# Reordered start-up schedule: modulation, weight-fold and first projection steps, with ada PSUM bank reassignment and a wait before the squares

A Trainium2 kernel in raw Bass, reviewed for correctness before it was run.

## The reference

~~~python
import numpy as np
import jax
import jax.numpy as jnp
def _softmax(x, axis=-1):
    return jax.nn.softmax(x, axis=axis)
def _gelu(x):
    return jax.nn.gelu(x, approximate=True)
def _silu(x):
    return jax.nn.silu(x)
def _sigmoid(x):
    return jax.nn.sigmoid(x)
def _layernorm(x, axis=-1, eps=1e-05):
    m = jnp.mean(x, axis=axis, keepdims=True)
    v = jnp.var(x, axis=axis, keepdims=True)
    return (x - m) / jnp.sqrt(v + eps)
def _scatter_add(tgt, idx, src, axis=0):
    return tgt.at[idx].add(src)
def _segment_sum(src, seg, n):
    return jax.ops.segment_sum(src, seg, n)
kernel_name = 'mk_cond_resid_d1_seqx_r4_689616'
def setup_inputs(seed: int=0):
    np.random.seed(seed)
    _w = jnp.asarray
    def _rec_inputs():
        import jax
        import jax.numpy as jnp
        _rk = jax.random.key(seed)
        x = -5.13e-06 + 0.01765 * jax.random.normal(jax.random.fold_in(_rk, 1), (2, 1024, 256), jnp.float32)
        _lenS = 1024 - jax.random.randint(jax.random.fold_in(_rk, 7), (2,), 0, max(1, 1024 // 4) + 1, jnp.int32)
        _lenS2 = 1024 - jax.random.randint(jax.random.fold_in(_rk, 8), (2,), 0, max(1, 1024 // 4) + 1, jnp.int32)
        cond_1024 = 0.0061147 + 1.02565 * jax.random.normal(jax.random.fold_in(_rk, 11), (2, 256), jnp.float32)
        return (x, cond_1024)
    x, cond_1024 = _rec_inputs()
    def _L0_cond_setup():
        import math
        import jax, jax.numpy as jnp
        import numpy as np
        EPS = 1e-07
        MAX_TANH_ARG = 1.0 - 1e-05
        def _norm(x):
            return jnp.sqrt(jnp.sum(x * x, axis=-1, keepdims=True)).clip(EPS)
        def logmap0(x):
            n = _norm(x)
            return jnp.arctanh(jnp.clip(n, EPS, MAX_TANH_ARG)) * x / n
        def expmap0(v):
            n = _norm(v)
            return jnp.tanh(n) * v / n
        def mobius_add(x, y):
            x2 = jnp.sum(x * x, -1, keepdims=True)
            y2 = jnp.sum(y * y, -1, keepdims=True)
            xy = jnp.sum(x * y, -1, keepdims=True)
            num = (1 + 2 * xy + y2) * x + (1 - x2) * y
            den = (1 + 2 * xy + x2 * y2).clip(EPS)
            return num / den
        def plin(x, w, b):
            return expmap0(logmap0(x) @ w + b)
        def layer_norm(x, eps=1e-06):
            m = x.mean(-1, keepdims=True)
            v = ((x - m) ** 2).mean(-1, keepdims=True)
            return (x - m) / jnp.sqrt(v + eps)
        def _beta(a, b):
            return math.exp(math.lgamma(a) + math.lgamma(b) - math.lgamma(a + b))
        D, H, FF = (256, 16, 1024)
        HD = D // H
        BETA_N = _beta(D / 2, 0.5)
        BETA_H = _beta(HD / 2, 0.5)
        def _to_heads(p):
            B, S, _ = p.shape
            t = logmap0(p).reshape(B, S, H, HD) * (BETA_H / BETA_N)
            return expmap0(jnp.transpose(t, (0, 2, 1, 3)))
        def _from_heads(ph):
            B, _, S, _ = ph.shape
            t = logmap0(ph) * (BETA_N / BETA_H)
            t = jnp.transpose(t, (0, 2, 1, 3)).reshape(B, S, D)
            return expmap0(t)
        key = jax.random.key(seed)
        ks = jax.random.split(key, 20)
        B, S = (4, 256)
        x = expmap0(0.02 * jax.random.normal(ks[0], (B, S, D), jnp.float32))
        t_emb = jax.random.normal(ks[1], (B, 1, D), jnp.float32)
        g = lambda k, sh: 0.02 * jax.random.normal(k, sh, jnp.float32)
        return {'x': x, 't_emb': t_emb, 'w_q': g(ks[2], (D, D)), 'b_q': jnp.zeros((D,), jnp.float32), 'w_k': g(ks[3], (D, D)), 'b_k': jnp.zeros((D,), jnp.float32), 'w_v': g(ks[4], (D, D)), 'b_v': jnp.zeros((D,), jnp.float32), 'w_o': g(ks[5], (D, D)), 'b_o': jnp.zeros((D,), jnp.float32), 'w_f1': g(ks[6], (D, FF)), 'b_f1': jnp.zeros((FF,), jnp.float32), 'w_f2': g(ks[7], (FF, D)), 'b_f2': jnp.zeros((D,), jnp.float32), 'w_ada': g(ks[8], (D, 6 * D)), 'b_ada': jnp.zeros((6 * D,), jnp.float32)}
    _L0_cond_all = _L0_cond_setup()
    _L0_cond_in = {k: v for k, v in _L0_cond_all.items() if k in ('w_q', 'b_q', 'w_k', 'b_k', 'w_v', 'b_v', 'w_o', 'b_o', 'w_f1', 'b_f1', 'w_f2', 'b_f2', 'w_ada', 'b_ada')}
    del _L0_cond_all
    return {'x': x, 'cond_1024': cond_1024, 'L0_cond_w_q': _L0_cond_in['w_q'], 'L0_cond_b_q': _L0_cond_in['b_q'], 'L0_cond_w_k': _L0_cond_in['w_k'], 'L0_cond_b_k': _L0_cond_in['b_k'], 'L0_cond_w_v': _L0_cond_in['w_v'], 'L0_cond_b_v': _L0_cond_in['b_v'], 'L0_cond_w_o': _L0_cond_in['w_o'], 'L0_cond_b_o': _L0_cond_in['b_o'], 'L0_cond_w_f1': _L0_cond_in['w_f1'], 'L0_cond_b_f1': _L0_cond_in['b_f1'], 'L0_cond_w_f2': _L0_cond_in['w_f2'], 'L0_cond_b_f2': _L0_cond_in['b_f2'], 'L0_cond_w_ada': _L0_cond_in['w_ada'], 'L0_cond_b_ada': _L0_cond_in['b_ada']}
def reference(x, cond_1024, L0_cond_w_q, L0_cond_b_q, L0_cond_w_k, L0_cond_b_k, L0_cond_w_v, L0_cond_b_v, L0_cond_w_o, L0_cond_b_o, L0_cond_w_f1, L0_cond_b_f1, L0_cond_w_f2, L0_cond_b_f2, L0_cond_w_ada, L0_cond_b_ada):
    import jax
    import jax.numpy as jnp
    def _L0_cond_ref(x, t_emb, w_q, b_q, w_k, b_k, w_v, b_v, w_o, b_o, w_f1, b_f1, w_f2, b_f2, w_ada, b_ada):
        import math
        import jax, jax.numpy as jnp
        import numpy as np
        EPS = 1e-07
        MAX_TANH_ARG = 1.0 - 1e-05
        def _norm(x):
            return jnp.sqrt(jnp.sum(x * x, axis=-1, keepdims=True)).clip(EPS)
        def logmap0(x):
            n = _norm(x)
            return jnp.arctanh(jnp.clip(n, EPS, MAX_TANH_ARG)) * x / n
        def expmap0(v):
            n = _norm(v)
            return jnp.tanh(n) * v / n
        def mobius_add(x, y):
            x2 = jnp.sum(x * x, -1, keepdims=True)
            y2 = jnp.sum(y * y, -1, keepdims=True)
            xy = jnp.sum(x * y, -1, keepdims=True)
            num = (1 + 2 * xy + y2) * x + (1 - x2) * y
            den = (1 + 2 * xy + x2 * y2).clip(EPS)
            return num / den
        def plin(x, w, b):
            return expmap0(logmap0(x) @ w + b)
        def layer_norm(x, eps=1e-06):
            m = x.mean(-1, keepdims=True)
            v = ((x - m) ** 2).mean(-1, keepdims=True)
            return (x - m) / jnp.sqrt(v + eps)
        def _beta(a, b):
            return math.exp(math.lgamma(a) + math.lgamma(b) - math.lgamma(a + b))
        D, H, FF = (256, 16, 1024)
        HD = D // H
        BETA_N = _beta(D / 2, 0.5)
        BETA_H = _beta(HD / 2, 0.5)
        def _to_heads(p):
            B, S, _ = p.shape
            t = logmap0(p).reshape(B, S, H, HD) * (BETA_H / BETA_N)
            return expmap0(jnp.transpose(t, (0, 2, 1, 3)))
        def _from_heads(ph):
            B, _, S, _ = ph.shape
            t = logmap0(ph) * (BETA_N / BETA_H)
            t = jnp.transpose(t, (0, 2, 1, 3)).reshape(B, S, D)
            return expmap0(t)
        ada = t_emb @ w_ada + b_ada
        sh_msa, sc_msa, g_msa, sh_mlp, sc_mlp, g_mlp = jnp.split(ada, 6, axis=-1)
        residual = x
        xn = layer_norm(logmap0(x))
        xm = expmap0(xn * (1 + sc_msa) + sh_msa)
        q = _to_heads(plin(xm, w_q, b_q))
        k = _to_heads(plin(xm, w_k, b_k))
        v = _to_heads(plin(xm, w_v, b_v))
        qt, kt, vt = (logmap0(q), logmap0(k), logmap0(v))
        scores = jnp.einsum('bhqd,bhkd->bhqk', qt, kt) / math.sqrt(HD)
        attn = jax.nn.softmax(scores, axis=-1)
        out_h = expmap0(jnp.einsum('bhqk,bhkd->bhqd', attn, vt))
        attn_out = plin(_from_heads(out_h), w_o, b_o)
        attn_t = g_msa * logmap0(attn_out)
        x = mobius_add(residual, expmap0(attn_t))
        residual = x
        xn = layer_norm(logmap0(x))
        xm = expmap0(xn * (1 + sc_mlp) + sh_mlp)
        ff = plin(plin(xm, w_f1, b_f1), w_f2, b_f2)
        ff_t = g_mlp * logmap0(ff)
        return mobius_add(residual, expmap0(ff_t))
    x = x + _L0_cond_ref(x, cond_1024[:, None, :], L0_cond_w_q, L0_cond_b_q, L0_cond_w_k, L0_cond_b_k, L0_cond_w_v, L0_cond_b_v, L0_cond_w_o, L0_cond_b_o, L0_cond_w_f1, L0_cond_b_f1, L0_cond_w_f2, L0_cond_b_f2, L0_cond_w_ada, L0_cond_b_ada)
    return x
_drawn_inputs = setup_inputs
def setup_inputs(seed=0):
    import zlib
    import numpy as np
    out = dict(_drawn_inputs(seed))
    spreads = {'L0_cond_b_q': (0.0, 0.8),
     'L0_cond_b_k': (0.0, 0.8),
     'L0_cond_b_v': (0.0, 0.1),
     'L0_cond_b_o': (0.0, 0.1),
     'L0_cond_b_f1': (0.0, 0.1),
     'L0_cond_b_f2': (0.0, 0.1),
     'L0_cond_b_ada': (0.0, 0.1)}
    factors = {'L0_cond_w_q': 8.0, 'L0_cond_w_k': 8.0}
    for name, (base, spread) in spreads.items():
        noise = np.random.default_rng([zlib.crc32(name.encode()), seed]).standard_normal(out[name].shape)
        drawn = base * np.exp(spread * noise) if base else spread * noise
        out[name] = jnp.asarray(drawn.astype(out[name].dtype))
    for name, factor in factors.items():
        out[name] = (out[name] * factor).astype(out[name].dtype)
    return out
~~~

## The kernel before

This version passed the check below.

Parts that the change does not touch are left out, as marked.

~~~python
import math
from contextlib import ExitStack
import numpy as np
import concourse.bass as bass
from concourse import mybir
F32 = mybir.dt.float32
F16 = mybir.dt.float16
I32 = mybir.dt.int32
ALU = mybir.AluOpType
ACT = mybir.ActivationFunctionType
AX_X = mybir.AxisListType.X
P = 128
B, S, D, H, FF = 2, 1024, 256, 16, 1024
HD = D // H
KD = D // P
KF = FF // P
TILES = B * S // P
TB = TILES // B
CH = 2
HG = 4
RING = 3
QW = 512
GROUPS = B * (S // QW) * (H // HG)
KT = S // P
KTU = 2
UNITS = GROUPS * KT * KTU
UT = QW // P
LAYER_UNITS = TILES // UT
EPS = 1e-7
EPS2 = EPS * EPS
MAX_TANH = float(np.float32(1.0 - 1e-5))
A = math.atanh(MAX_TANH)
def _beta(a, b):
    return math.exp(math.lgamma(a) + math.lgamma(b) - math.lgamma(a + b))
C = _beta(HD / 2, 0.5) / _beta(D / 2, 0.5)
assert C * C > H and A * A / math.sqrt(HD) < 60
SH1, SC1, G1, SH2, SC2, G2 = range(6)
def _atanh_series():
    w = (0.5 - 0.5 * np.cos(np.pi * (np.arange(2000) + 0.5) / 2000)) / 9
    fit = np.polynomial.chebyshev.Chebyshev.fit(w, np.arctanh(np.sqrt(w)) / np.sqrt(w), 4)
    return [float(c) for c in fit.convert(kind=np.polynomial.Polynomial).coef]
ATANH = _atanh_series()
def group(g):
    n = H // HG
    return g // (2 * n), g // n % 2, g % n
def key_tile_order():
    first = [(g, kt) for part in (range(0, 4), range(4, 6), range(6, KT)) for g in range(2) for kt in part]
    return first + [(g, kt) for g in range(2, GROUPS) for kt in range(KT)]
ORDER = key_tile_order()
LAST = [ORDER.index((g, KT - 1)) for g in range(GROUPS)]
STAGES = [(g, *part) for part in ((0, 4), (4, 6), (6, KT)) for g in range(2)] + \
    [(g, 0, KT) for g in range(2, GROUPS)]
def timeline():
    fill = {}
    def put(unit, *jobs):
        for job in jobs:
            fill.setdefault(int(unit), []).append(job)
    out = [("ada", 0), ("ada_add", 0)] + [("ada", i) for i in range(1, 6)] + [("x_rstd", 0), ("u_all", 0)]
    out += [("uT", 0), ("za", 0), ("zv", 0), ("zb", 0)] + [("ada_add", i) for i in range(1, 6)]
    out += [("split", 0), ("parts", 0)]
    out += [("foldT", i) for i in range(4)]
    out += [("uT", 1), ("za", 1), ("zv", 1), ("zb", 1), ("foldF", 0), ("qkT", 0), ("qkT", 1)]
    out += [("split", 1), ("parts", 1), ("foldF", 1), ("foldB", 0)]
    out += [("uT", 2), ("za", 2), ("zv", 2), ("zb", 2), ("qkT", 2), ("qkT", 3)]
    out += [("stage", 0), ("stage", 1), ("sums_zero", 0)]
    put(0, ("split", 2))
    put(4, ("parts", 2))
    put(6, ("uT", 3))
    put(7, ("za", 3))
    put(8, ("zv", 3))
    put(9, ("zb", 3))
    put(10, ("qkT", 4))
    put(11, ("qkT", 5), ("stage", 2), ("stage", 3))
    put(12, ("split", 3))
    put(14, ("parts", 3))
    put(21, ("qkT", 6))
    put(22, ("qkT", 7), ("stage", 4), ("stage", 5))
    put(23, ("x_stats", 1))
    put(25, ("x_norm", 1))
    put(29, ("x_rstd", 1))
    for c, n in zip(range(TB // CH, TILES // CH), PROJ_AT):
        for kind, later in PROJ_STEPS:
            put(n + later, (kind, c))
        put(n + QKT_STEPS[0], ("qkT", 2 * c))
        put(n + QKT_STEPS[1], ("qkT", 2 * c + 1))
    def layers(v, n, d):
        for kind, later in LAYER_STEPS:
            m = {"oT": 2, "y": 2, "u2T": 2, "ff": UT}.get(kind, 1)
            for i in range(m):
                put(n + (later + i * (2 if kind == "ff" else 1)) * d, (kind, m * v + i))
    for v, n in enumerate(LAYERS_AT):
        layers(v, n, LAYERS_PACE)
    layers(LAYER_UNITS - 1, UNITS + 8, 1)
    for n in range(UNITS):
        out.append(("exp", n))
        if n % KTU == KTU - 1 and n >= 2 * KTU - 1:
            out.append(("sums", n // KTU - 1))
        for g in range(GROUPS):
            if n == KTU * LAST[g] + 5:
                out.append(("acc", g))
            if n == KTU * LAST[g] + 8:
                out.append(("accT", g))
            if g >= 2 and n == KTU * LAST[g - 2] + 4:
                out.append(("stage", STAGES.index((g, 0, KT))))
        out += fill.pop(n, [])
    out += [("sums", UNITS // KTU - 1), ("acc", GROUPS - 1), ("accT", GROUPS - 1)]
    for n in sorted(fill):
        out += fill[n]
    return out
PROJ_AT = (31, 54, 77, 100)
PROJ_STEPS = (("u", 0), ("u_sq", 2), ("uT", 4), ("za", 6), ("zv", 8), ("zb", 9), ("split", 11), ("parts", 14))
QKT_STEPS = (20, 22)
LAYER_STEPS = (("oT", 0), ("y", 2), ("gy", 4), ("mid", 7), ("mid_tanh", 9), ("x1", 10), ("x1_norm", 14),
               ("x1_rstd", 18), ("u2", 21), ("u2_norm", 24), ("u2T", 24), ("ff", 26), ("end", 33), ("end_y", 36),
               ("end_norm", 39), ("end_tanh", 42))
LAYERS_AT = (74, 138, 202)
LAYERS_PACE = 1.2
TIMELINE = timeline()
SCORES, SUMS = 2, 6
def bank_of(kind, n):
    early = n < 2 if kind == "zb" else n < 4
    return {
        "ada": lambda: SUMS + 1 if n == 0 else SCORES + n - 1, "uT": lambda: 0, "za": lambda: 1, "zv": lambda: 0,
        "zb": lambda: SUMS + 1 if early else 1, "foldT": lambda: SUMS, "foldF": lambda: SUMS,
        "foldB": lambda: SUMS, "qT": lambda: SCORES + 2 * (n % 2) if early else 0,
        "kT": lambda: SCORES + 1 + 2 * (n % 2) if early else 1, "accT": lambda: n % 2,
        "oT": lambda: n % 2, "y": lambda: n % 2, "u2T": lambda: n % 2, "ff": lambda: n % 2,
    }[kind]()
TOKEN_STEPS = ("x_rstd", "u_all", "u_sq", "x1_rstd", "mid", "mid_tanh", "u2_norm", "end", "end_norm", "end_tanh")
def uses_of_banks():
    at, count = {}, [0] * 8
    for kind, n in TIMELINE:
        keys = {"qkT": ("kT", "qT")}.get(kind, (kind,))
        if kind in ("ada", "uT", "za", "zv", "zb", "foldT", "foldF", "foldB", "qkT", "accT", "oT", "y", "u2T", "ff"):
            for key in keys:
                bank = bank_of(key, n)
                at[key, n] = (bank, count[bank])
                count[bank] += 1
    return at, count
BANK_USE, BANK_USES = uses_of_banks()
def build(nc, x, cond_t, w_ada, b_ada, w_qkv, b_qkv, w_o, b_o, w_f1, b_f1, b_f1_cols, w_f2, b_f2, out):
    with ExitStack() as ctx:
        def sb(name, shape, dt=F32):
            return ctx.enter_context(nc.sbuf_tensor(name, shape, dt))
        def sem(name):
            return ctx.enter_context(nc.semaphore(name))
        x_sb = sb("x_sb", [P, TILES, D])
        qT = sb("qT", [P, B, H // 2, S], F16)
        kT = sb("kT", [P, B, H // 2, S], F16)
        kz = sb("kz", [P, 2, HG, S], F16)
        v1 = sb("v1", [P, TILES, H, HD + 1])
        probs = sb("probs", [P, RING, HG, QW])
        attn0 = sb("attn0", [P, TB, D])
        accT = sb("accT", [P, QW])
        wo_sb = sb("wo_sb", [P, KD, D])
        fg = sb("fg", [P, KD, 2 * D])
        fg_row = sb("fg_row", [P, 2 * D])
        wqkv_sb = sb("wqkv_sb", [P, KD, 3 * D])
        bqkv_sb = sb("bqkv_sb", [P, 3 * D])
        bo_sb = sb("bo_sb", [P, D])
        b2_sb = sb("b2_sb", [P, D])
        mods = sb("mods", [P, B, 6, D])
        identf = sb("identf", [P, P])
        ident = sb("ident", [P, P], F16)
        proj = sb("proj", [P, 4608])
        lay = sb("lay", [P, 2, UT, D])
        small = sb("small", [P, 696])
        u_two = proj[:, 0:512].rearrange("p (t d) -> p t d", t=CH)
        uT = proj[:, 512:1024].rearrange("p (t k m) -> p t k m", t=CH, k=KD)
        z = proj[:, 1024:2560].rearrange("p (t n) -> p t n", t=CH)
        sq = proj[:, 2560:4096].rearrange("p (t n) -> p t n", t=CH)
        q_parts = proj[:, 2560:3584].bitcast(F16).rearrange("p (h s e) -> p h s e", s=4, e=HD)
        k_parts = proj[:, 3584:4608].bitcast(F16).rearrange("p (h s e) -> p h s e", s=4, e=HD)
        q_used = qT[:].bitcast(F32)[:, 0, :, 0:D]
        y_sb, x1 = q_used[:, 0:UT], q_used[:, UT:2 * UT]
        u2 = lay[:, 0]
        tT = lay[:, 1].rearrange("p t (k m) -> p t k m", k=KD)
        gz = lay[:, 1]
        pr = probs[:].rearrange("p r h q -> p (r h q)")
        w2w1 = pr[:, 0:4096].rearrange("p (f n) -> p f n", f=KF)
        b1_sb = pr[:, 4096:4096 + FF]
        ada_sb = qT[:, 1].rearrange("p h s -> p (h s)").bitcast(F32)[:, 0:3072].rearrange("p (k n) -> p k n", k=KD)
        k_later = kT[:, 1].rearrange("p h s -> p (h s)").bitcast(F32)
        u_batch = k_later[:, 0:TB * D].rearrange("p (t d) -> p t d", d=D)
        bada_sb = k_later[:, TB * D:TB * D + 6 * D]
        w1_sb = attn0[:].rearrange("p t d -> p (t d)").rearrange("p (k n) -> p k n", k=KD)
        attn1 = kT[:, 0].rearrange("p h s -> p (h s)").bitcast(F32)[:, 0:TB * D].rearrange("p (t d) -> p t d", d=D)
        attn = [attn0[:], attn1]
        dump = mods[:, 0, SH1:SC1 + 1]
        def u_of(c):
            return u_batch[:, CH * c:CH * (c + 1)] if CH * c < TB else u_two
        at = [0]
        def cols(n):
            at[0] += n
            return small[:, at[0] - n:at[0]]
        stats = cols(2 * TILES).rearrange("p (t s) -> p t s", s=2)
        x_n2, x_rstd, b1_n2 = cols(TILES), cols(TILES), cols(1)
        cols(1)
        cond_sb = cols(KD * B).rearrange("p (k b) -> p k b", k=KD)
# ... lines 200 to 211 left out
        wk_ps = ctx.enter_context(nc.psum_tensor("wk_ps", [P, 2, 512], F32))
        sc_ps = ctx.enter_context(nc.psum_tensor("sc_ps", [P, 2, 2, QW], F32))
        acc_ps = ctx.enter_context(nc.psum_tensor("acc_ps", [P, 2, QW], F32))
# ... lines 215 to 249 left out
        block = ctx.enter_context(nc.Block())
        def full(eng, key, n):
            bank, use = BANK_USE[key, n]
            eng.wait_ge(bank_full[bank], use + 1)
# ... lines 254 to 257 left out
        def kz_sem(stage):
            return kz_ready[stage if stage < 6 else STAGES[stage][0] % 2]
        def on_pool(kind, n):
            return (kind in ("x_rstd", "u_sq") and n > 0
                    or kind in TOKEN_STEPS and kind not in ("x_rstd", "u_all", "u_sq") and n < LAYER_UNITS - 1)
        def token_step(work, kind, n):
            eng, mark, link, ts, mul, add = work.eng, work.mark, work.link, work.ts, work.mul, work.add
# ... lines 265 to 270 left out
            def mobius_factors(x2, tanhs):
# ... lines 272 to 283 left out
                ts(t_, t_, EPS, ALU.max).then_inc(ab_ready, 1)
            if kind in ("x_rstd", "x1_rstd"):
                eng.wait_ge(logs_ready, n + 1 if kind == "x_rstd" else B + n + 1)
                st, rstd = ((stats[:, TB * n:TB * (n + 1)], x_rstd[:, TB * n:TB * (n + 1)]) if kind == "x_rstd"
                            else (st1, rstd1))
                w = st.shape[1]
                t2, s = rowt[1][:, 0:w], rowt[3][:, 0:w]
# ... lines 291 to 296 left out
                mul(rstd, s, t2).then_inc(rstd_ready, 1)
            elif kind in ("u_all", "u_sq"):
                w = TB if kind == "u_all" else CH
                eng.wait_ge(usq_ready, TB if kind == "u_all" else CH * (n + 1))
                if kind == "u_sq":
                    drained(eng, "zb", n - 1)
                work.clip(ru[:, 0:w], usq[:, 0:w], clip_t[:, 0:w]).then_inc(ru_ready, 1)
            elif kind == "mid":
# ... lines 305 to 358 left out
                        sp.dma_start(kz[rows, g % 2, odd::2, P * t0:P * t1],
                                     kT[rows, b, 2 * hg:2 * hg + 2, P * t0:P * t1]).then_inc(kz_sem(n), 16)
                elif kind == "end_tanh":
                    sp.wait_ge(out_ready, n + 1)
                    sp.dma_start(out[:, UT * n:UT * (n + 1)], u2).then_inc(stored, 16)
            sp.wait_ge(stored, 16 * LAYER_UNITS)
        @block.gpsimd
        def _(pool):
            n = 0
            for t in (identf, ident):
                pool.memset(t[:], 0.0).then_inc(pool_chain, 1)
                n += 1
                pool.wait_ge(pool_chain, n)
                pool.affine_select(out=t[:], in_=t[:], compare_op=ALU.not_equal, fill=1.0, base=0,
                                   pattern=[[-1, P]], channel_multiplier=1).then_inc(consts, 1)
            pool.memset(v1[:, :, :, HD:HD + 1], 1.0).then_inc(consts, 1)
            pool.memset(kz[:].bitcast(F32), 0.0).then_inc(consts, 1)
            work = Work(pool, pool_chain, pool=True)
            work.count = n
            for kind, n in TIMELINE:
                if on_pool(kind, n):
                    token_step(work, kind, n)
                elif kind == "parts":
                    pool.wait_ge(heads_ready, n + 1)
                    f = ss[:, 0:CH * 3 * H].rearrange("p (t h) -> p t h", t=CH)
                    values = [work.tt(v1[:, CH * n + t, :, 0:HD],
                                      z[:, t, 2 * D:3 * D].rearrange("p (h e) -> p h e", e=HD),
                                      f[:, t, 2 * H:3 * H].unsqueeze(2).to_broadcast([P, H, HD]), ALU.mult)
                              for t in range(CH)]
                    work.mark(values[0])
                    values[1].then_inc(values_ready, 1)
        @block.scalar
        def _(act):
            act.dma_start(bada_sb, b_ada.partition_broadcast(P)).then_inc(ld_bada, 16)
            act.dma_start(bqkv_sb[:], b_qkv.partition_broadcast(P)).then_inc(ld_bqkv, 16)
            act.dma_start(b1c_sb, b_f1_cols).then_inc(ld_b1c, 16)
            act.dma_start(b1_sb, b_f1.partition_broadcast(P)).then_inc(ld_b1, 16)
            act.dma_start(bo_sb[:], b_o.partition_broadcast(P)).then_inc(ld_bo, 16)
            act.dma_start(b2_sb[:], b_f2.partition_broadcast(P)).then_inc(ld_b2, 16)
            def square(a, junk, total):
                return act.activation(junk, a, ACT.Square, accum_out=total)
            def copy(o, key, n):
                bank, freed = full(act, key, n)
                if o.dtype == F16:
                    bank = bank.bitcast(F16)
                if len(o.shape) == 3:
                    bank = bank.rearrange("p (h m) -> p h m", m=o.shape[2])
                act.activation(o, bank, ACT.Copy).then_inc(freed, 1)
            chain = 0
            tanhs = 0
            for kind, n in TIMELINE:
                if kind == "u_all":
                    for t in range(TB):
                        act.wait_ge(u_ready, t + 1)
                        square(u_batch[:, t], lay[:, t // UT, t % UT], usq[:, t:t + 1]).then_inc(usq_ready, 1)
                elif kind == "u_sq":
                    act.wait_ge(u_ready, CH * (n + 1))
                    for t in range(CH):
                        square(u_two[:, t], sq[:, 0, D * t:D * (t + 1)], usq[:, t:t + 1]).then_inc(usq_ready, 1)
                elif kind == "uT" and CH * n < TB:
                    copy(uT.rearrange("p t k m -> p (t k m)"), kind, n)
                elif kind == "foldT":
                    copy(w2w1[:, 2 * n:2 * n + 2, D:2 * D], kind, n)
                elif kind == "foldF":
                    copy(fg[:, n], kind, n)
                elif kind == "foldB":
                    copy(fg_row[:], kind, n)
                    act.wait_ge(ld_b1, 16)
                    square(b1_sb, b1_sb, b1_n2).then_inc(b1sq_ready, 1)
                elif kind == "split":
                    for t in range(CH):
                        drained(act, ("zv", "zb")[t], n)
                        act.activation(sq[:, t], z[:, t], ACT.Square).then_inc(zsq_ready, 1)
                elif kind == "qkT" and n < TB:
                    copy(kT[:, 0, :, P * n:P * (n + 1)], "kT", n)
                    copy(qT[:, 0, :, P * n:P * (n + 1)], "qT", n)
                elif kind == "exp":
                    kt = n // KTU
                    act.wait_ge(scores_ready, n + 1)
                    if n % KTU == 0 and kt >= RING:
                        act.wait_ge(sums_done, kt - RING + 1)
                    act.activation(probs[:, kt % RING, 2 * (n % 2):2 * (n % 2) + 2], sc_ps[:, n % 2],
                                   ACT.Exp, scale=1.0 / math.sqrt(HD)).then_inc(probs_ready, 1)
                elif kind == "mid":
                    act.wait_ge(gy_ready, 2 * n + 1)
                    if n:
                        act.wait_ge(stored, 16 * n)
                    for i, (a, total) in enumerate(((y_sb, s1), (x1, s2))):
                        for t in range(UT):
                            last = square(a[:, t], (u2, gz)[i][:, t], total[:, t:t + 1])
                    last.then_inc(ysq_ready, 1)
                elif kind == "u2_norm":
                    act.wait_ge(u2_ready, n + 1)
                    for t in range(UT):
                        last = square(u2[:, t], y_sb[:, t], usq2[:, t:t + 1])
                    last.then_inc(u2sq_ready, 1)
                elif kind == "end_norm":
                    act.wait_ge(gy_ready, 2 * n + 2)
                    for i, (a, total) in enumerate(((y_sb, s1), (gz, s2))):
                        for t in range(UT):
                            if i:
                                act.wait_ge(act_chain, chain - UT + 1 + t)
                            last = square(a[:, t], u2[:, t], total[:, t:t + 1])
                            if not i:
                                last.then_inc(act_chain, 1)
                                chain += 1
                    last.then_inc(ysq_ready, 1)
                elif kind in ("mid_tanh", "end_tanh"):
                    tanhs += 1
                    act.wait_ge(norm_ready, tanhs)
                    act.activation(tanh_out, tanh_in, ACT.Tanh).then_inc(tanh_ready, 1)
        @block.tensor
        def _(pe):
            def take(key, n):
                bank, use = BANK_USE[key, n]
                if use:
                    pe.wait_ge(bank_free[bank], use)
                return banks[bank], bank_full[bank]
            def product(o, lhs, rhs):
                for k in range(KD):
                    mm = pe.matmul(o, lhs(k), rhs(k), start=(k == 0), stop=(k == KD - 1))
                return mm
            def turn(bank, tiles):
                i = 0
                for tile in tiles:
                    for k in range(KD):
                        mm = pe.transpose(bank[:, P * i:P * (i + 1)], tile[:, P * k:P * (k + 1)], identf[:])
                        i += 1
                return mm
            for kind, n in TIMELINE:
                if kind == "ada":
                    if n == 0:
                        pe.wait_ge(ld_cond, 16)
                    if n < 3:
                        pe.wait_ge(ld_ada[n], 16)
                    bank, filled = take(kind, n)
                    product(bank, lambda k: cond_sb[:, k, n // 3:n // 3 + 1].to_broadcast([P, P]),
                            lambda k: ada_sb[:, k, 512 * (n % 3):512 * (n % 3 + 1)]).then_inc(filled, 1)
                elif kind == "foldT":
                    if n == 0:
                        pe.wait_ge(ld_f1, 16)
# ... lines 500 to 504 left out
                    mm.then_inc(filled, 1)
                elif kind in ("foldF", "foldB"):
                    bank, filled = take(kind, n)
                    if n == 0:
                        pe.wait_ge(ld_f2, 16)
                        pe.wait_ge(ld_b1c, 16)
                    for f in range(KF):
                        lhs = (w2w1[:, f, D + P * n:D + P * (n + 1)] if kind == "foldF"
                               else b1c_sb[:, f:f + 1].to_broadcast([P, P]))
                        mm = pe.matmul(bank, lhs, w2w1[:, f], start=(f == 0), stop=(f == KF - 1))
                    mm.then_inc(filled, 1)
                elif kind == "uT":
                    bank, filled = take(kind, n)
                    pe.wait_ge(u_ready, CH * (n + 1))
                    if n == 0:
                        pe.wait_ge(consts, 4)
                    turn(bank, [u_of(n)[:, t] for t in range(CH)]).then_inc(filled, 1)
                elif kind == "za":
                    if n == 0:
                        pe.wait_ge(ld_qkv, 16)
                    drained(pe, "uT", n)
                    bank, filled = take("za", n)
                    product(bank, lambda k: uT[:, 0, k], lambda k: wqkv_sb[:, k, 0:2 * D]).then_inc(filled, 1)
                elif kind == "zv":
                    bank, filled = take("zv", n)
                    for t in range(CH):
                        mm = product(bank[:, D * t:D * (t + 1)], lambda k: uT[:, t, k],
                                     lambda k: wqkv_sb[:, k, 2 * D:3 * D])
                    mm.then_inc(filled, 1)
                elif kind == "zb":
                    bank, filled = take("zb", n)
                    product(bank, lambda k: uT[:, 1, k], lambda k: wqkv_sb[:, k, 0:2 * D]).then_inc(filled, 1)
                elif kind == "qkT":
                    pe.wait_ge(parts_ready, n // CH + 1)
                    for parts, key in ((k_parts, "kT"), (q_parts, "qT")):
                        bank, filled = take(key, n)
                        for h in range(H // 2):
                            h0 = H * (n % CH) + 2 * h
                            mm = pe.transpose(bank.bitcast(F16)[:, P * h:P * (h + 1)],
                                              parts[:, h0:h0 + 2].rearrange("p h s e -> p (h s e)"), ident[:])
                        mm.then_inc(filled, 1)
                elif kind == "exp":
                    g, kt = ORDER[n // KTU]
                    b, qh, hg = group(g)
                    if n == 0:
                        for i in range(SCORES, SUMS):
                            pe.wait_ge(bank_free[i], BANK_USES[i])
                    for i, (sg, t0, _) in enumerate(STAGES):
                        if n % KTU == 0 and (g, kt) == (sg, t0):
                            pe.wait_ge(kz_sem(i), 32 * (g // 2 + 1) if g >= 2 else 32)
                    if n >= 2:
                        pe.wait_ge(probs_ready, n - 1)
                    for j in range(2):
                        mm = pe.matmul(sc_ps[:, n % 2, j], kz[:, g % 2, 2 * (n % 2) + j, P * kt:P * (kt + 1)],
                                       qT[:, b, 2 * hg + n % 2, QW * qh:QW * (qh + 1)], start=True, stop=True)
                    mm.then_inc(scores_ready, 1)
                elif kind == "sums":
# ... lines 562 to 585 left out
                elif kind == "y":
# ... lines 587 to 590 left out
                    for t in range(2):
                        mm = product(bank[:, D * t:D * (t + 1)], lambda k: tT[:, 2 * (n % 2) + t, k],
                                     lambda k: wo_sb[:, k])
                    mm.then_inc(filled, 1)
                elif kind == "u2T":
# ... lines 596 to 598 left out
                elif kind == "ff":
                    if n == 0:
                        drained(pe, "foldB", 0)
                    drained(pe, "u2T", n // 2)
                    bank, filled = take(kind, n)
                    product(bank, lambda k: tT[:, n % UT, k], lambda k: fg[:, k]).then_inc(filled, 1)
        @block.vector
        def _(dve):
# ... lines 607 to 659 left out
            def modulate(o, rows, st, rstd, scale, shift, w, u_sem, each):
                first = []
                for t in range(w + 1):
                    if t < w:
                        first.append(mark(stt(o(t), rows(t), st(t), scale, ALU.subtract, ALU.mult)))
                    if t:
                        after(first[t - 1])
                        row = stt(o(t - 1), o(t - 1), rstd(t - 1), shift, ALU.mult, ALU.add)
                        if each or t == w:
                            row.then_inc(u_sem, 1)
                        else:
                            mark(row)
            def mobius_ab(uses):
# ... lines 673 to 683 left out
            for kind, n in TIMELINE:
                if kind in TOKEN_STEPS and not on_pool(kind, n) and kind not in ("u_all", "end_tanh"):
                    token_step(work, kind, n)
                if kind == "ada_add":
                    bank, freed = full(dve, "ada", n)
                    tt(mods[:, n // 3, 2 * (n % 3):2 * (n % 3) + 2].rearrange("p m d -> p (m d)"), bank,
                       bada_sb[:, 512 * (n % 3):512 * (n % 3 + 1)], ALU.add).then_inc(freed, 1)
# ... lines 691 to 694 left out
                elif kind == "x_norm":
                    row_norm(stats[:, TB * n:TB * (n + 1)], x_n2[:, TB * n:TB * (n + 1)], TB)
                elif kind in ("u_all", "u"):
                    w, dst = (TB, u_batch) if kind == "u_all" else (CH, u_two)
                    t0 = 0 if kind == "u_all" else CH * n
                    b = t0 // TB
                    if kind == "u_all":
                        drained(dve, "ada", 0)
                    if n in (0, TB // CH):
                        dve.wait_ge(rstd_ready, b + 1)
                    modulate(lambda t: dst[:, t], lambda t: x_sb[:, t0 + t], lambda t: stats[:, t0 + t, 0:1],
                             lambda t: x_rstd[:, t0 + t:t0 + t + 1], mods[:, b, SC1], mods[:, b, SH1], w,
                             u_ready, True)
                    if kind == "u_all":
                        token_step(work, kind, n)
                elif kind == "uT" and CH * n >= TB:
                    bank, freed = full(dve, kind, n)
                    dve.tensor_copy(uT.rearrange("p t k m -> p (t k m)"), bank).then_inc(freed, 1)
                elif kind in ("za", "zv", "zb"):
                    if n == 0:
                        dve.wait_ge(ld_bqkv, 16)
                    t0 = CH * n if CH * n < TB else 0
                    bank, freed = full(dve, kind, n)
                    if kind == "za":
                        if n:
                            dve.wait_ge(values_ready, n)
                        dve.wait_ge(ru_ready, max(1, n - TB // CH + 2))
                        stt(z[:, 0, 0:2 * D], bank, ru[:, t0:t0 + 1], bqkv_sb[:, 0:2 * D],
                            ALU.mult, ALU.add).then_inc(freed, 1)
                    elif kind == "zv":
                        mark(stt(z[:, 0, 2 * D:], bank[:, 0:D], ru[:, t0:t0 + 1], bqkv_sb[:, 2 * D:],
                                 ALU.mult, ALU.add))
                        stt(z[:, 1, 2 * D:], bank[:, D:2 * D], ru[:, t0 + 1:t0 + 2], bqkv_sb[:, 2 * D:],
                            ALU.mult, ALU.add).then_inc(freed, 1)
                    else:
                        stt(z[:, 1, 0:2 * D], bank, ru[:, t0 + 1:t0 + 2], bqkv_sb[:, 0:2 * D],
                            ALU.mult, ALU.add).then_inc(freed, 1)
                elif kind == "split":
                    if n:
                        dve.wait_ge(values_ready, n)
# ... lines 735 to 743 left out
                    stt(ss[:, 0:nh].rearrange("p (s h) -> p s h", h=H),
                        rn[:, 0:nh].rearrange("p (s h) -> p s h", h=H), A,
                        rn[:, nh:].unsqueeze(2).to_broadcast([P, CH * 3, H]), ALU.mult, ALU.min
                        ).then_inc(heads_ready, 1)
                elif kind == "parts":
                    dve.wait_ge(heads_ready, n + 1)
                    f = ss[:, 0:CH * 3 * H].rearrange("p (t h) -> p t h", t=CH)
# ... lines 751 to 755 left out
                    for t in range(CH):
                        after(qk[t])
                        for s, parts in ((0, q_parts), (1, k_parts)):
                            his.append(mark(dve.tensor_copy(
                                parts[:, H * t:H * (t + 1), 0],
                                z[:, t, D * s:D * (s + 1)].rearrange("p (h e) -> p h e", e=HD))))
                    los = []
                    for t in range(CH):
                        for s, parts, lo in ((0, q_parts, 2), (1, k_parts, 1)):
                            after(his[2 * t + s])
                            los.append(mark(tt(parts[:, H * t:H * (t + 1), lo],
                                               z[:, t, D * s:D * (s + 1)].rearrange("p (h e) -> p h e", e=HD),
                                               parts[:, H * t:H * (t + 1), 0], ALU.subtract)))
                    mark(dve.tensor_copy(q_parts[:, :, 1], q_parts[:, :, 0]))
                    after(los[-1])
                    mark(dve.tensor_copy(q_parts[:, :, 3], q_parts[:, :, 2]))
                    dve.tensor_copy(k_parts[:, :, 2:4], k_parts[:, :, 0:2]).then_inc(parts_ready, 1)
                elif kind == "qkT" and n >= TB:
                    for key, dst in (("kT", kT), ("qT", qT)):
                        bank, freed = full(dve, key, n)
                        dve.tensor_copy(dst[:, 1, :, P * (n - TB):P * (n - TB + 1)],
                                        bank.bitcast(F16).rearrange("p (h m) -> p h m", m=P)).then_inc(freed, 1)
                elif kind == "sums_zero":
                    for i in range(SUMS, 8):
                        dve.wait_ge(bank_free[i], BANK_USES[i])
                    dve.memset(acc_ps[:], 0.0).then_inc(sums_zeroed, 1)
                elif kind == "acc":
                    dve.wait_ge(sums_done, LAST[n] + 1)
                    if n:
                        full(dve, "accT", n - 1)
                    dve.tensor_copy(accT[:], acc_ps[:, n % 2]).then_inc(acc_ready, 1)
                elif kind == "accT":
                    b, qh, hg = group(n)
                    bank, freed = full(dve, kind, n)
                    rows = bank.rearrange("p (t h e) -> p t h e", h=HG, e=32)
                    link(dve.reciprocal(rden, rows[:, :, :, HD]))
# ... lines 792 to 794 left out
                elif kind in ("oT", "u2T"):
                    bank, freed = full(dve, kind, n)
                    dve.tensor_copy(tT[:, 2 * (n % 2):2 * (n % 2) + 2].rearrange("p t k m -> p (t k m)"), bank
                                    ).then_inc(freed, 1)
                elif kind == "y":
                    if n == 0:
                        dve.wait_ge(ld_bo, 16)
                    bank, freed = full(dve, kind, n)
                    mark(stt(y_sb[:, 2 * (n % 2)], bank[:, 0:D], 1.0 / C, bo_sb[:], ALU.mult, ALU.add))
                    stt(y_sb[:, 2 * (n % 2) + 1], bank[:, D:], 1.0 / C, bo_sb[:], ALU.mult, ALU.add).then_inc(freed, 1)
                elif kind == "gy":
# ... lines 806 to 808 left out
                    dve.wait_ge(gy_ready, 2 * n + 1)
                    dots(lambda t: x1[:, t], lambda t: x_sb[:, UT * n + t], s3, 3 * n + 1)
                elif kind == "x1":
                    mobius_ab(2 * n + 1)
# ... lines 813 to 820 left out
                elif kind == "u2":
# ... lines 822 to 824 left out
                    dve.wait_ge(rstd_ready, B + n + 1)
                    modulate(lambda t: u2[:, t], lambda t: x1[:, t], lambda t: st1[:, t, 0:1],
                             lambda t: rstd1[:, t:t + 1], mods[:, b, SC2], mods[:, b, SH2], UT,
                             u2_ready, False)
                    dve.wait_ge(u2_ready, n + 1)
                    dots(lambda t: u2[:, t], lambda t: fg_row[:, D:2 * D], d2, 3 * n + 2)
                elif kind == "ff":
                    bank, freed = full(dve, kind, n)
                    t = n % UT
                    if not t:
# ... lines 835 to 840 left out
                elif kind == "end_y":
# ... lines 842 to 853 left out
                    dve.wait_ge(gy_ready, 2 * n + 2)
                    dots(lambda t: gz[:, t], lambda t: x1[:, t], s3, 3 * n + 3)
                elif kind == "end_tanh":
                    if not on_pool(kind, n):
# ... lines 858 to 867 left out
class Work:
# ... lines 869 to 890 left out
    def rsqrt(self, y, a, t):
        self.link(self.ts(y.bitcast(I32), a.bitcast(I32), -0.5, ALU.mult, float(0x5F3759DF), ALU.add))
        for _ in range(3):
            self.link(self.mul(t, y, y))
            if self.pool:
                self.link(self.mul(t, t, a))
                self.link(self.ts(t, t, -0.5, ALU.mult, 1.5, ALU.add))
                self.link(self.mul(y, y, t))
            else:
                self.link(self.stt(t, t, -0.5, a, ALU.mult, ALU.mult))
                self.link(self.stt(y, t, 1.5, y, ALU.add, ALU.mult))
# ... lines 902 to 905 left out
def kernel(x, cond_1024, L0_cond_w_q, L0_cond_b_q, L0_cond_w_k, L0_cond_b_k, L0_cond_w_v, L0_cond_b_v,
# ... lines 907 to 927 left out
    ap = {k: nc.dram_tensor(k, a.shape, mybir.dt.from_np(a.dtype), kind="ExternalInput").ap()
          for k, a in arrays.items()}
    out = nc.dram_tensor("out_x", (P, TILES, D), F32, kind="ExternalOutput").ap()
# ... lines 931 to 936 left out
~~~

## The change

The change reorders the prologue so that the engines wait less on one another before the first score unit. The weight-fold transposes and the last modulation product move into gaps in the first projection chunks, and the second chunk's squares come before the head transposes are copied out. Modulation product 0 moves to bank 6 and product 5 to bank 7 to fit the new order. Because the squares reuse the storage of the q and k parts, the scalar engine now waits for the previous chunk's last transpose before writing them.

~~~diff
--- before.py
+++ after.py
@@ -54,15 +54,14 @@
     fill = {}
     def put(unit, *jobs):
         for job in jobs:
             fill.setdefault(int(unit), []).append(job)
-    out = [("ada", 0), ("ada_add", 0)] + [("ada", i) for i in range(1, 6)] + [("x_rstd", 0), ("u_all", 0)]
-    out += [("uT", 0), ("za", 0), ("zv", 0), ("zb", 0)] + [("ada_add", i) for i in range(1, 6)]
-    out += [("split", 0), ("parts", 0)]
-    out += [("foldT", i) for i in range(4)]
-    out += [("uT", 1), ("za", 1), ("zv", 1), ("zb", 1), ("foldF", 0), ("qkT", 0), ("qkT", 1)]
-    out += [("split", 1), ("parts", 1), ("foldF", 1), ("foldB", 0)]
-    out += [("uT", 2), ("za", 2), ("zv", 2), ("zb", 2), ("qkT", 2), ("qkT", 3)]
+    out = [("ada", 0), ("ada_add", 0)] + [("ada", i) for i in range(1, 5)] + [("x_rstd", 0), ("u_all", 0)]
+    out += [("uT", 0), ("za", 0), ("zv", 0), ("zb", 0)] + [("foldT", i) for i in range(4)] + [("ada", 5)]
+    out += [("ada_add", i) for i in range(1, 5)]
+    out += [("uT", 1), ("split", 0), ("ada_add", 5), ("parts", 0), ("za", 1), ("zv", 1), ("zb", 1), ("split", 1)]
+    out += [("qkT", 0), ("qkT", 1), ("foldF", 0), ("uT", 2), ("parts", 1), ("za", 2), ("zv", 2), ("zb", 2)]
+    out += [("foldF", 1), ("qkT", 2), ("qkT", 3), ("foldB", 0)]
     out += [("stage", 0), ("stage", 1), ("sums_zero", 0)]
     put(0, ("split", 2))
     put(4, ("parts", 2))
     put(6, ("uT", 3))
@@ -119,9 +118,9 @@
 SCORES, SUMS = 2, 6
 def bank_of(kind, n):
     early = n < 2 if kind == "zb" else n < 4
     return {
-        "ada": lambda: SUMS + 1 if n == 0 else SCORES + n - 1, "uT": lambda: 0, "za": lambda: 1, "zv": lambda: 0,
+        "ada": lambda: {0: SUMS, 5: SUMS + 1}.get(n, SCORES + n - 1), "uT": lambda: 0, "za": lambda: 1, "zv": lambda: 0,
         "zb": lambda: SUMS + 1 if early else 1, "foldT": lambda: SUMS, "foldF": lambda: SUMS,
         "foldB": lambda: SUMS, "qT": lambda: SCORES + 2 * (n % 2) if early else 0,
         "kT": lambda: SCORES + 1 + 2 * (n % 2) if early else 1, "accT": lambda: n % 2,
         "oT": lambda: n % 2, "y": lambda: n % 2, "u2T": lambda: n % 2, "ff": lambda: n % 2,
@@ -425,8 +424,10 @@
                     copy(fg_row[:], kind, n)
                     act.wait_ge(ld_b1, 16)
                     square(b1_sb, b1_sb, b1_n2).then_inc(b1sq_ready, 1)
                 elif kind == "split":
+                    if n:
+                        full(act, "qT", CH * n - 1)
                     for t in range(CH):
                         drained(act, ("zv", "zb")[t], n)
                         act.activation(sq[:, t], z[:, t], ACT.Square).then_inc(zsq_ready, 1)
                 elif kind == "qkT" and n < TB:
~~~

## The check

The check is the build for the chip, then a run in the instruction-level simulator with its race detector on. The run must end, and the outputs must be finite and agree with the reference within bounds. The ways it can end:

A. it passes
B. a data race: two accesses to the same memory (SBUF, PSUM or DRAM) that nothing orders, a PSUM bank conflict among them
C. a semaphore race: a wait that different increments can meet, or an increment or clear that is not ordered with a wait and can change what the wait sees
D. deadlock or hang: instructions wait on each other for ever, whether the build finds the cycle, the simulator stops, or the run times out
E. NaN or inf turns up in an output or on the way
F. wrong values: finite, but they differ from the reference by more than the check allows
G. a read of memory that was never written or still holds another tile's data, or an access out of bounds
H. the build refuses the kernel: no space, an operand or instruction that the hardware rules do not allow, or a check of the builder such as low-precision accumulation
I. the chip stops the program with an error

## The review, before the run

**Storage shared by `sq` and the parts.** This is the riskiest place. `sq` is `proj[:, 2560:4096]`; `q_parts` and `k_parts` cover 2560:4608.
- ACT used to copy `qkT` 0 and 1 before `split` 1, so its own `full` waits ordered the transposes' reads before the squares. `split` 1 now comes first on ACT.
- The new `full(act, "qT", CH * n - 1)` replaces that. For n=1 it names qT 1, which is bank 4, use 1 (after ada 3), so ACT waits for `bank_full[4] >= 2`.
- PE issues kT before qT and completes in order, so that increment covers all four transpose groups. Through `parts_ready` it also covers DVE's writes of the parts and its earlier reads of `sq`.
- DVE `parts` 1 overwrites the parts only after DVE `split` 1, which consumes ACT's new squares. It is therefore ordered behind the same transposes.
- For n=2, 3 and 4, ACT has already copied the named tile. For n=5 to 7 the keys are qT 9, 11 and 13, all issued on PE before that chunk's `zv`, on which ACT already waits.

**Bank counts.**
- Bank 6: ada 0, foldT 0–3, foldF 0, foldF 1, foldB; eight uses.
- Bank 7: zb 0, ada 5, zb 1; three uses.
- Banks 2–5: ada 1–4, then two transposes each.
- Banks 0 and 1 keep the order uT, zv, uT, zv and za, za, za, zb.
- Every refill passes `pe.wait_ge(bank_free[bank], use)`, so one bank's drains are ordered even where DVE and ACT both increment (as in bank 6). `sums_zero` and the first `exp` use `BANK_USES`, which follows the new timeline.

**Semaphores already past their target.** ACT copies uT 1 before `split` 0, so `bank_free[0]` can be 3 when `split` 0 asks for 2. The increments remain uT 0, zv 0, uT 1 in a forced order, so the wait still implies zv 0. For zb 0, `bank_free[7] >= 1` is met first by zb 0; ada 5 cannot fill before that.

**Cycles.**
- PE zb 1 needs `ada_add` 5. DVE runs that after `split` 0, which needs ACT `split` 0, which follows the uT 1 copy, which needs PE uT 1. PE issues uT 1 before za 1, so the chain closes.
- ACT `split` 1 needs PE qkT 1. That needs `parts` 0 and banks 2–5 freed by `ada_add` 1–4. None of it needs a later ACT step.
- DVE then drains za 1, zv 1 and zb 1 before its own `split` 1.
- PE zb 2 needs DVE za 2, after `parts` 1; ACT has already passed `split` 1.
- foldF 1 needs the foldF 0 copy, and foldB the foldF 1 copy; ACT keeps that order. `qkT` 2 and 3 need the `qkT` 0 and 1 copies, also earlier on ACT.

**Other reused buffers.**
- `uT`: each overwrite waits for the next turn on PE, after the previous zb.
- `z`: ACT's reads finish before DVE `split`, and Pool's reads are covered by `values_ready`.
- `ada_sb` and `bada_sb` lie in batch 1 of `qT` and `kT`, first overwritten at `qkT` 8, long after ada 5 and its add.
- `w2w1`: foldF 0 waits for `bank_free[6] >= 5`, so all four foldT copies are in. Probabilities overwrite it only after `scores_ready`, behind foldB on PE.

**Modulation inputs and coverage.** `u_all` needs only `ada_add` 0, and `drained(dve, "ada", 0)` follows it to bank 6. ada 5 reuses weight chunk 2, whose load ada 2 awaited. Each ada, add, fold, turn, projection, split and parts step still appears once.

**Numerics.** No arithmetic, shape or dtype changes; ada matmuls still start their accumulation group.

Least trust goes to the `split` 1 wait, since it alone now separates the squares from the transposes' reads. The named tile is the last reader, so it holds.

Chances: A 88%, B 4%, C 2%, D 3%, E 0.5%, F 1%, G 0.5%, H 0.5%, I 0.5%.
Forecast: A

## The result

The version passed the check.

## An earlier try

An earlier version of this change failed with a data race:

~~~text
RaceCondition: Single-core race (core 0)
WRITE(proj) without proper synchronization with prior op READ(proj) which is PE instruction #61, but this WRITE is only synchronized with PE instructions through #50.
Prior Instruction I-2071 :  PE Matmult wait:S[bank2_free]>=1 out=[dt.float16@sc_ps_set:[[4096, 128], [1, 128]]] in=[dt.float16@ident_set:[[128, 128], [1, 128]], dt.float16@proj_set+5120:[[9216, 128], [1, 128]]] start_tensor_calc=True stop_tensor_calc=True is_transpose=True tile_size=(128, 128) tile_position=(0, 0) 
Current Instruction I-1138 : ACT Activation wait:S[bank0_free]>=4 out=[dt.float32@proj_set+2560:[[4608, 128], [1, 768]]] in=[dt.float32@proj_set+1024:[[4608, 128], [1, 768]], 0, 1, 0] func=ActivationFunctionType.Square  update:S[zsq_ready]++1
~~~

From that version to this one:

~~~diff
--- before.py
+++ after.py
@@ -419,18 +419,20 @@
                 elif kind == "foldT":
                     copy(w2w1[:, 2 * n:2 * n + 2, D:2 * D], kind, n)
                 elif kind == "foldF":
                     copy(fg[:, n], kind, n)
                 elif kind == "foldB":
                     copy(fg_row[:], kind, n)
                     act.wait_ge(ld_b1, 16)
                     square(b1_sb, b1_sb, b1_n2).then_inc(b1sq_ready, 1)
                 elif kind == "split":
+                    if n:
+                        full(act, "qT", CH * n - 1)
                     for t in range(CH):
                         drained(act, ("zv", "zb")[t], n)
                         act.activation(sq[:, t], z[:, t], ACT.Square).then_inc(zsq_ready, 1)
                 elif kind == "qkT" and n < TB:
                     copy(kT[:, 0, :, P * n:P * (n + 1)], "kT", n)
                     copy(qT[:, 0, :, P * n:P * (n + 1)], "qT", n)
                 elif kind == "exp":
                     kt = n // KTU
                     act.wait_ge(scores_ready, n + 1)
~~~

## Which parts matter

Each of these was run through the same check:

- the change without its part at lines 58 to 64 (from `out = [("ada", 0), ("ada_add", 0)] + [("ada", i) for i in range(1, 6)]`) of the kernel before: deadlocked ("DeadlockException: Deadlock detected! / simulate(): machine quiescent with 43 timeline(s) still parked — deadlock: /   core 0 I-1126: parked on SemWait { wait: SyncWait { sync_type: semaphore, id: 134, ant_name: Some("bank7_free"), wait_mode: sem_ge_imm, wait_value: Some(2), wait_reg: None }, receive_overhead_ns: 8 }")
- the change without its part at lines 123 to 123 (from `"ada": lambda: SUMS + 1 if n == 0 else SCORES + n - 1, "uT": lambda: 0`) of the kernel before: passed the check
- the change without its part at lines 429 to 429 (from `for t in range(CH):`) of the kernel before: failed with a data race ("RaceCondition: Single-core race (core 0) / WRITE(proj) without proper synchronization with prior op READ(proj) which is PE instruction #61, but this WRITE is only synchronized with PE instructions through #50. / Prior Instruction I-2071 :  PE Matmult wait:S[bank2_free]>=1 out=[dt.float16@sc_ps_set:[[4096, 128], [1, 128]]] in=[dt.float16@ident_set:[[128, 128], [1, 128]], dt.float16@proj_set+5120:[[9216, 128], [1, 128]]] start_tensor_calc=True stop_tensor_calc=True is_transpose=True tile_size=(128, 128) tile_position=(0, 0) ")

## Why

**The wait before the squares.** `sq` is `proj[:, 2560:4096]`. `q_parts` starts at the same column, 2560, and ends at 3584; `k_parts` follows to 4608. ACT's squares of chunk 1 therefore overwrite operands of PE's transposes of chunk 0.

In the old timeline ACT met `("qkT", 0)` and `("qkT", 1)` before `("split", 1)`. Its two copies for each waited on the transposes' banks, so the order came for free. The new timeline puts `("split", 1)` first and removes that.

The remaining waits are `drained(act, ("zv", "zb")[t], n)`. They concern zv 1 and zb 1, and PE issues both before `qkT` 0, so they prove nothing about the transposes.

The earlier try shows exactly this pair:
- The ACT write waits for `bank0_free` to reach 4. Bank 0 takes uT 0, zv 0, uT 1, zv 1, so the fourth increment is zv 1 and the write is the first square of `split` 1.
- The PE read starts at float16 element 5120 of `proj`, which is float32 column 2560, the start of `q_parts`. It waits for `bank2_free` at 1. Bank 2 holds ada 1, then qT 0, so it is the first transpose of qT 0.

`full(act, "qT", CH * n - 1)` closes the gap. For n = 1 it names qT 1 in bank 4, which had ada 3 before it, so ACT waits for the second fill of that bank. PE issues kT before qT for each tile, so qT 1 is the last of the four groups. Leaving the wait out brings the same race back, so this line is necessary.

Two nearby slips would have broken it; neither was run. Naming `"kT"` would leave qT 1's reads of columns 3072 to 3584 unordered against squares that cover them. Naming tile `CH * n` would make `split` 1 wait for qT 2, whose transposes need `parts` 1, which needs `split` 1.

**Bank 7.** PE must fill a bank in the order in which DVE drains it. In the new timeline both go zb 0, then ada 5.

The run that kept the old timeline with the new banks shows the mismatch. There PE issues ada 5 before zb 0, and both use bank 7. DVE handles `("zb", 0)` before `("ada_add", 5)`. PE's zb 0 waits for `ada_add` 5 to free the bank, while DVE stands earlier, at zb 0, waiting for PE's zb 0 fill. The message shows a wait for `bank7_free` at 2, which neither side can reach. It does not name that waiter's engine.

**The bank move itself.** The new timeline also passed with the old banks: ada 0 in bank 7 ahead of zb 0, ada 5 in bank 6 between foldT 3 and foldF 0. Drain order matches fill order there too. The move is not needed to pass.

**New order across engines.** `split` 0 on ACT comes after the uT 1 copy. PE's uT 1 waits for zv 0 to be drained from bank 0 and for `u_ready`, both of which DVE gives before its `split` 0, and PE issues uT 1 ahead of za 1. DVE can then reach `("ada_add", 5)`, which frees bank 7 for zb 1. `BANK_USE` and `BANK_USES` are computed from `TIMELINE`, so the counts follow the reorder without edits.

**Not settled.** The runs show that the orders pass the check, not that they are faster. Why the banks were moved is not shown. The bodies of `drained` and some DVE steps are left out; the target of 4 for zv 1 fits a wait for use plus one.

## On a chip

The new wait lets one semaphore on the last transpose stand for four groups of transposes; the Trainium skill's page "TensorE: Matmul & The Clock Gate" supports this, since matmuls complete in program order. Whether the reordered start-up is faster on a chip rests on nothing shown.

## The review in hindsight

The forecast was right, and the deciding step was the first one: "ACT used to copy `qkT` 0 and 1 before `split` 1, so its own `full` waits ordered the transposes' reads before the squares." It found the order that the reorder removed, and then checked that qT 1 is the last reader. The earlier try and the run without the wait confirm the statement that the wait "alone now separates the squares from the transposes' reads".

The bank counts and the cycle check were right as well. They followed the fill and drain order of bank 7, which is where the half-applied version deadlocked. The one thing the runs correct is in the stated intent, that the bank move was made "to fit the new order": the new order also passes with the old banks.

## What to carry to other kernels

When a step moves ahead of another on one engine's queue, list the waits that the later step used to perform and ask which buffers they protected by accident; storage that is a view of another buffer comes first. An explicit wait that replaces them should name the last reader, which stands for the earlier ones where the readers complete in order, as PE's matmuls do here; a wait on work issued before that reader proves nothing about it. When work moves between PSUM banks, compare for each bank the order in which one engine fills it with the order in which the other drains it: here a timeline and a bank table that did not match deadlocked.
